# A change to a kernel

A Trainium2 kernel in raw Bass. Each change is traced through the code before it is run; then its result is given, and at the end why.

## The reference

~~~python
import numpy as np
import jax
import jax.numpy as jnp
def _softmax(x, axis=-1):
    return jax.nn.softmax(x, axis=axis)
def _gelu(x):
    return jax.nn.gelu(x, approximate=True)
def _silu(x):
    return jax.nn.silu(x)
def _sigmoid(x):
    return jax.nn.sigmoid(x)
def _layernorm(x, axis=-1, eps=1e-05):
    m = jnp.mean(x, axis=axis, keepdims=True)
    v = jnp.var(x, axis=axis, keepdims=True)
    return (x - m) / jnp.sqrt(v + eps)
def _scatter_add(tgt, idx, src, axis=0):
    return tgt.at[idx].add(src)
def _segment_sum(src, seg, n):
    return jax.ops.segment_sum(src, seg, n)
kernel_name = 'mk_adj_resnorm_d1_adj_r2_bf0363'
def setup_inputs(seed: int=0):
    np.random.seed(seed)
    _w = jnp.asarray
    def _rec_inputs():
        import jax
        import jax.numpy as jnp
        _gk = jax.random.key(seed)
        x = -0.000929 + 1 * jax.random.normal(jax.random.fold_in(_gk, 1), (8192, 128), jnp.float32)
        _a = jax.random.bernoulli(jax.random.fold_in(_gk, 2), 0.000244141, (8192, 8192))
        adj = _a.astype(jnp.int32)
        return (x, adj)
    x, adj = _rec_inputs()
    def _L0_gnn_setup():
        import jax, jax.numpy as jnp
        import numpy as np
        N = 4096
        D_IN = 128
        D_OUT = 128
        ALPHA = 0.2
        NEG = -9000000000000000.0
        key = jax.random.key(seed)
        k1, k2, k3, k4 = jax.random.split(key, 4)
        input = jax.random.normal(k1, (N, D_IN), dtype=jnp.float32)
        adj = jax.random.randint(k2, (N, N), 0, 2, dtype=jnp.int32)
        lim_w = 1.414 * np.sqrt(6.0 / (D_IN + D_OUT))
        W = jax.random.uniform(k3, (D_IN, D_OUT), jnp.float32, -lim_w, lim_w)
        lim_a = 1.414 * np.sqrt(6.0 / (2 * D_OUT + 1))
        a = jax.random.uniform(k4, (2 * D_OUT, 1), jnp.float32, -lim_a, lim_a)
        return {'input': input, 'adj': adj, 'W': W, 'a': a}
    _L0_gnn_all = _L0_gnn_setup()
    _L0_gnn_in = {k: v for k, v in _L0_gnn_all.items() if k in ('W', 'a')}
    del _L0_gnn_all
    return {'x': x, 'adj': adj, 'L0_gnn_W': _L0_gnn_in['W'], 'L0_gnn_a': _L0_gnn_in['a']}
def reference(x, adj, L0_gnn_W, L0_gnn_a):
    import jax
    import jax.numpy as jnp
    def _L0_gnn_ref(input, adj, W, a):
        import jax, jax.numpy as jnp
        import numpy as np
        N = 4096
        D_IN = 128
        D_OUT = 128
        ALPHA = 0.2
        NEG = -9000000000000000.0
        h = input @ W
        a1 = a[:D_OUT, 0]
        a2 = a[D_OUT:, 0]
        e = (h @ a1)[:, None] + (h @ a2)[None, :]
        e = jnp.where(e > 0, e, ALPHA * e)
        e = jnp.where(adj > 0, e, NEG)
        attention = jax.nn.softmax(e, axis=1)
        h_prime = attention @ h
        return jax.nn.elu(h_prime)
    x = _layernorm(x + _L0_gnn_ref(x, adj, L0_gnn_W, L0_gnn_a), axis=-1)
    return x
_drawn_inputs = setup_inputs
def setup_inputs(seed=0):
    import zlib
    import numpy as np
    out = dict(_drawn_inputs(seed))
    spreads = {}
    factors = {}
    for name, (base, spread) in spreads.items():
        noise = np.random.default_rng([zlib.crc32(name.encode()), seed]).standard_normal(out[name].shape)
        drawn = base * np.exp(spread * noise) if base else spread * noise
        out[name] = jnp.asarray(drawn.astype(out[name].dtype))
    for name, factor in factors.items():
        out[name] = (out[name] * factor).astype(out[name].dtype)
    return out
~~~

## The kernel

This version passes the check below. Parts that the changes do not touch are left out, as marked.

~~~python
from contextlib import ExitStack
import concourse.bass as bass
from concourse import mybir
SLOTS = 10
CHUNKS = 5
NEG = -9000000000000000.0
ALPHA = 0.2
EPS = 1e-5
class Steps:
    def __init__(self, eng, sem):
        self.eng, self.sem, self.n = eng, sem, 0
    def after(self, instruction):
        self.n += 1
        instruction.then_inc(self.sem, 1)
        self.eng.wait_ge(self.sem, self.n)
def hold(eng, sem, value, spare):
    eng.wait_ge(sem, value)
    eng.sem_inc(spare, 1)
def graph_attention(nc, x, adj, W, a, out):
    fp32, i32, u32, bf16 = mybir.dt.float32, mybir.dt.int32, mybir.dt.uint32, mybir.dt.bfloat16
    ACT, ALU, AX = mybir.ActivationFunctionType, mybir.AluOpType, mybir.AxisListType
    N, D = x.shape
    P = 128
    assert D == P and adj.shape[0] == N and adj.shape[1] == N
    TILES = N // P
    HALF = N // 2
    BITS = 8
    FOLD = HALF // BITS
    assert FOLD == 512
    PAIR = 2
    GROUPS = 2
    BODY = PAIR * GROUPS
    BODIES = TILES // BODY
    HALVES = 2 * BODY
    LOAD_SLOTS = 4
    LOW_ONE = 2.0 ** -133
    UNIT = 2.0 ** -23
    PEELS = 2
    EXP_BITS = 0x7f800000
    FIRST_EXP = 127 + 9
    COL_0 = FOLD * (FIRST_EXP + BITS - 1) + HALF
    NO_CODE = COL_0 - N - FOLD
    EDGES = CHUNKS * P // PAIR
    def pieces(t):
        for c in range(CHUNKS):
            lo, hi = max(c * P, t * EDGES), min((c + 1) * P, (t + 1) * EDGES)
            if lo < hi:
                yield c, lo - c * P, hi - c * P, lo - t * EDGES
    SPANS = [[piece[0] for piece in pieces(t)] for t in range(PAIR)]
    SPAN = len(SPANS[0])
    assert all(len(span) == SPAN for span in SPANS)
    CODES = 16
    SENT = CODES + 2
    ROW_COL, START_COL = CODES, CODES + 1
    adj_tiles = adj.rearrange("(t p) c -> t p c", p=P)
    out_tiles = out.rearrange("(t p) c -> p t c", p=P)
    x_tiles = x.rearrange("(t p) c -> p t c", p=P)
    with ExitStack() as stack:
        sb = lambda name, shape, dt: stack.enter_context(nc.sbuf_tensor(name, shape, dt))
        ps = lambda name, shape, dt: stack.enter_context(nc.psum_tensor(name, shape, dt))
        sem = lambda name: stack.enter_context(nc.semaphore(name))
        x_sb = sb("x_sb", [P, TILES, D], fp32)
        adj_sb = sb("adj_sb", [P, LOAD_SLOTS, HALF], i32)
        adj_low = adj_sb[:].bitcast(bf16).rearrange("p s (c two) -> p s c two", two=2)
# ... lines 65 to 67 left out
        bit_ident = sb("bit_ident", [P, BITS, P], bf16)
# ... lines 69 to 76 left out
        before = sb("before", [P, P], fp32)
# ... lines 78 to 92 left out
        minus_half = sb("minus_half", [P, PAIR], fp32)
# ... lines 94 to 140 left out
        empty_diag = sb("empty_diag", [P, GROUPS, PAIR, P], fp32)
        z_one = sb("z_one", [P, PAIR, D], fp32)
        z_exp = sb("z_exp", [P, GROUPS, PAIR, D], fp32)
        elu = sb("elu", [P, PAIR, D], fp32)
        stats = sb("stats", [P, PAIR, 6], fp32)
        mean_var = sb("mean_var", [P, GROUPS, PAIR, 2], fp32)
        var_eps = sb("var_eps", [P, PAIR], fp32)
        guess_i = sb("guess_i", [P, PAIR], i32)
        rstd = sb("rstd", [P, GROUPS, PAIR], fp32)
        scaled_mean = sb("scaled_mean", [P, PAIR], fp32)
        shift = sb("shift", [P, GROUPS, PAIR], fp32)
        late_var = sb("late_var", [P, GROUPS, PAIR], fp32)
        newton = sb("newton", [P, PAIR], fp32)
        newton2 = sb("newton2", [P, PAIR], fp32)
        n_bad_f = sb("n_bad_f", [P, 1], fp32)
        n_bad = sb("n_bad", [1, 1], i32)
        key = sb("key", [P, TILES], fp32)
        key_max = sb("key_max", [P, 1], fp32)
        this_key = sb("this_key", [1, 1], fp32)
        this_row = sb("this_row", [1, 1], i32)
        key_bc = sb("key_bc", [P, 1], fp32)
        adj_row = sb("adj_row", [TILES, P], i32)
        x_row = sb("x_row", [1, D], fp32)
        t_all = sb("t_all", [P, TILES], fp32)
        x_dot = sb("x_dot", [1, D], fp32)
# ... lines 166 to 185 left out
        r_out = sb("r_out", [1, D], fp32)
        fold = ps("fold", [P, LOAD_SLOTS, FOLD], fp32)
        small = ps("small", [P, 512], fp32)
        x_att_ps = ps("x_att_ps", [P, PAIR, 256], fp32)
        h_ps = ps("h_ps", [P, PAIR, 256], fp32)
        misc = ps("misc", [P, 512], fp32)
        starts_ps = misc[:, 160:160 + PAIR]
        edge_in_ps = small[:, 64:64 + CHUNKS * SENT].rearrange("p (c k) -> p c k", k=SENT)
        t_row_ps = misc[:, 192:192 + PAIR * SLOTS].rearrange("p (t k) -> p t k", k=SLOTS)
        share_ps = small[:, 256:256 + CHUNKS * SLOTS].rearrange("p (c k) -> p c k", k=SLOTS)
        x_loaded = [sem(f"x_loaded{q}") for q in range(4)]
        weights_loaded = sem("weights_loaded")
        loaded = [sem(f"loaded{s}") for s in range(LOAD_SLOTS)]
        gathered = [sem(f"gathered{g}") for g in range(GROUPS)]
        out_stored = sem("out_stored")
        x_again = sem("x_again")
        iotas_ready = sem("iotas_ready")
        v_const = sem("v_const")
        consts_ready = sem("consts_ready")
        w_turned = sem("w_turned")
        wt_ready = sem("wt_ready")
        wa_made = sem("wa_made")
        x_summed = sem("x_summed")
        x_mean_ready = sem("x_mean_ready")
        nb_cleared = sem("nb_cleared")
        squared = sem("squared")
        folded = sem("folded")
        picked = sem("picked")
        listed = sem("listed")
        v_step = sem("v_step")
# ... lines 216 to 257 left out
        sp_spare, pool_spare, act_spare, pe_spare, dve_spare = [
            sem(f"{e}_spare") for e in ("sp", "pool", "act", "pe", "dve")]
        def stage(i, g, k):
            j, place = i - (k - g + 1) // GROUPS, (g - k) % GROUPS
            return None if isinstance(j, int) and not 0 <= j < BODIES else (j, place)
        def steps(eng, step):
            for n in range(3 * GROUPS):
                step(n // GROUPS, n % GROUPS)
            with eng.Fori(3, BODIES - 1) as i:
                for g in range(GROUPS):
                    step(i, g)
        STORES = [(0, 12), (12, 24), (24, GROUPS * BODIES - 5)] + [(GROUPS * BODIES - k, GROUPS * BODIES - k + 1)
                                                                   for k in (5, 4, 3)]
        x_back = adj_sb[:, 2:4, :].bitcast(fp32).rearrange("p s (t c) -> p (s t) c", c=D)
        final = (BODIES - 1, GROUPS - 1)
        back1, back2, back3, back4, back5 = (stage(*final, k) for k in range(1, 6))
        is_final = lambda j, g: isinstance(j, int) and (j, g) == final
        is_late = lambda j, g: isinstance(j, int) and (j, g) in (back1, final)
        in_pair = lambda bank: bank.rearrange("p (t c) -> p t c", c=256)
        h_of = lambda j, g: in_pair(fold[:, g, :]) if is_late(j, g) else h_ps
        x_att_of = lambda j, g: in_pair(fold[:, 2, :]) if is_final(j, g) else x_att_ps
        tiles_of = lambda j, g: bass.ds(j * BODY + g * PAIR, PAIR)
        nb_of = lambda j, g: nb[:, GROUPS if is_final(j, g) else g, :, :]
        first = lambda j: isinstance(j, int) and j == 0
        count = lambda j, g: j * GROUPS + (g + 1)
        landings = lambda i, h: i * (16 * HALVES // LOAD_SLOTS) + 16 * (h // LOAD_SLOTS + 1)
        def edges_to_rows(eng, j, g):
            hold(eng, edge_in_ready, count(j, g), pool_spare if eng is nc.gpsimd else dve_spare)
            for t in range(PAIR):
                for k, c in enumerate(SPANS[t]):
                    last_one = eng.tensor_scalar(edge_row[:, g, t, k, :], row_iota[:, t * P:(t + 1) * P],
                                                 edge_in[:, c, ROW_COL:ROW_COL + 1], None, ALU.is_equal)
            last_one.then_inc(edge_row_made, 1)
        def spread_weights(eng, j, g):
            spare = pool_spare if eng is nc.gpsimd else dve_spare
            hold(eng, edge_w_ready, count(j, g), spare)
            if not (first(j) and g == 0):
                hold(eng, summed, count(j, g) - 1, spare)
            for t in range(PAIR):
                for k, c in enumerate(SPANS[t]):
                    if eng is nc.vector:
                        last_one = eng.tensor_scalar(spread[:, t, k, :], edge_row[:, g, t, k, :], edge_w[:, c:c + 1],
                                                     None, ALU.mult)
                if eng is nc.gpsimd:
                    mine = edge_w[:, SPANS[t][0]:SPANS[t][0] + SPAN]
                    last_one = eng.tensor_tensor(spread[:, t, :, :], edge_row[:, g, t, :, :],
                                                 mine.unsqueeze(2).to_broadcast([P, SPAN, P]), ALU.mult)
            last_one.then_inc(spread_ready, 1)
        with nc.Block() as block:
            @block.sync
            def _(sp):
                Q = TILES // 4
                def step(i, g):
                    for h in range(g * 2 * PAIR, (g + 1) * 2 * PAIR):
                        if not (first(i) and h < LOAD_SLOTS):
                            sp.wait_ge(squared, i * HALVES + (h + 1 - LOAD_SLOTS))
                            sp.wait_ge(folded, i * HALVES + (h + 1 - LOAD_SLOTS))
                        tile = adj_tiles[bass.ds(i * BODY + h // 2, 1), :, (h % 2) * HALF:(h % 2 + 1) * HALF]
                        nc.sync.dma_start(adj_sb[:, h % LOAD_SLOTS, :], tile.rearrange("o p c -> (o p) c")
                                          ).then_inc(loaded[h % LOAD_SLOTS], 16)
                    if first(i) and g == 0:
                        for q in range(4):
                            nc.sync.dma_start(x_sb[:, q * Q:(q + 1) * Q, :],
                                              x_tiles[:, q * Q:(q + 1) * Q, :]).then_inc(x_loaded[q], 16)
                steps(sp, step)
                step(*back1)
                step(*final)
                for lo, hi in STORES:
                    sp.wait_ge(scaled, hi)
                    nc.sync.dma_start(out_tiles[:, lo * PAIR:hi * PAIR, :], x_sb[:, lo * PAIR:hi * PAIR, :]
                                      ).then_inc(out_stored, 16)
                for k, (j, g) in enumerate((back1, final)):
                    sp.wait_ge(late_scaled, k + 1)
                    nc.sync.dma_start(out_tiles[:, tiles_of(j, g), :], x_sb[:, tiles_of(j, g), :]
                                      ).then_inc(out_stored, 16)
                sp.wait_ge(out_stored, 16 * (len(STORES) + 2))
                sp.wait_ge(n_bad_ready, 1)
                n = sp.value_load(n_bad[0:1, 0:1], min_val=0, max_val=N)
                with sp.If(n > 0):
                    nc.sync.dma_start(x_back, x_tiles).then_inc(x_again, 16)
                    sp.wait_ge(x_again, 16)
                    with sp.Fori(0, n) as r:
                        hold(sp, row_picked, r + 1, sp_spare)
                        row = sp.value_load(this_row[0:1, 0:1], min_val=0, max_val=N - 1)
                        nc.sync.dma_start(adj_row[:], adj[bass.ds(row, 1), :].rearrange(
                            "o (c q) -> (o c) q", q=P)).then_inc(row_loaded, 16)
                        nc.sync.dma_start(x_row[:], x[bass.ds(row, 1), :]).then_inc(row_loaded, 16)
                        hold(sp, row_done, r + 1, sp_spare)
                        nc.sync.dma_start(out[bass.ds(row, 1), :], r_out[:]).then_inc(row_stored, 16)
                        hold(sp, row_stored, (r + 1) * 16, sp_spare)
            @block.gpsimd
            def _(pool):
                nc.gpsimd.iota(offset[:], pattern=[[1, P]], base=0, channel_multiplier=-1).then_inc(iotas_ready, 1)
                nc.gpsimd.iota(half_base[:].rearrange("p (t h) s -> p t h s", h=2),
                               pattern=[[0, PAIR], [-HALF, 2], [0, 8]], base=HALF,
                               channel_multiplier=0).then_inc(iotas_ready, 1)
                nc.gpsimd.iota(col_int[:], pattern=[[1, FOLD]], base=-FOLD // 2, channel_multiplier=0
                               ).then_inc(iotas_ready, 1)
                nc.gpsimd.iota(row_id[:], pattern=[[P, TILES]], base=1, channel_multiplier=1).then_inc(iotas_ready, 1)
                nc.gpsimd.iota(edge_iota[:], pattern=[[EDGES, PAIR], [1, EDGES]], base=0, channel_multiplier=0
                               ).then_inc(iotas_ready, 1)
                nc.gpsimd.iota(edge_less_slot[:], pattern=[[P, CHUNKS], [-1, SLOTS]], base=0, channel_multiplier=1
                               ).then_inc(iotas_ready, 1)
                nc.gpsimd.iota(row_iota[:], pattern=[[1, PAIR * P]], base=1, channel_multiplier=0).then_inc(iotas_ready, 1)
                nc.gpsimd.memset(nb[:], 0.0).then_inc(nb_cleared, 1)
                pool.wait_ge(consts_ready, 1)
                pool.wait_ge(nb_cleared, 1)
                def norm_factors(j, g):
                    hold(pool, stats_ready, count(j, g), pool_spare)
                    if not first(j):
                        hold(pool, scaled, count(j, g) - GROUPS, pool_spare)
                    pool.sem_clear(p_step)
                    v = Steps(pool, p_step)
                    v.after(nc.gpsimd.tensor_tensor(var_eps[:], mean_var[:, g, :, 1], eps_all[:], ALU.add))
                    v.after(nc.gpsimd.tensor_tensor(rstd[:, g, :], var_eps[:], minus_half[:], ALU.pow))
                    v.after(nc.gpsimd.tensor_tensor(scaled_mean[:], mean_var[:, g, :, 0], rstd[:, g, :], ALU.mult))
                    nc.gpsimd.tensor_tensor(shift[:, g, :], scaled_mean[:], minus_one[:], ALU.mult
                                            ).then_inc(norm_ready, 1)
                def late_factors(j, g):
                    hold(pool, late_ready, g + 1, pool_spare)
                    nc.gpsimd.tensor_tensor(rstd[:, g, :], late_var[:, g, :], minus_half[:], ALU.pow
                                            ).then_inc(late_norm, 1)
                def mark_empty(j, g):
                    hold(pool, listed, count(j, g), pool_spare)
                    if not first(j):
                        hold(pool, summed, count(j, g) - GROUPS, pool_spare)
                    for t in range(PAIR):
                        last = nc.gpsimd.tensor_scalar(empty_diag[:, g, t, :], ident[:], found[:, t:t + 1], None,
                                                       ALU.is_gt)
                    last.then_inc(diag_made, 1)
                def tally(j, g):
                    tiles = bass.ds(j * BODY + g * PAIR, PAIR)
                    halves = bass.ds(j * HALVES + g * 2 * PAIR, 2 * PAIR)
                    hold(pool, squared, j * HALVES + (g + 1) * 2 * PAIR, pool_spare)
                    nc.gpsimd.tensor_copy(half_sum_all[:, halves], half_sum[:, g * 2 * PAIR:(g + 1) * 2 * PAIR]
                                          ).then_inc(sums_kept, 1)
                    hold(pool, routed, count(j, g), pool_spare)
                    nc.gpsimd.tensor_copy(counts_all[:, :, tiles], counts[:]).then_inc(tallied, 1)
                def gather(j, g):
                    hold(pool, indexed, count(j, g), pool_spare)
                    if not first(j) and not is_final(j, g):
                        hold(pool, summed, count(j, g) - GROUPS, pool_spare)
                    for c in range(CHUNKS):
                        nc.gpsimd.indirect_dma_start(
                            out=nb_of(j, g)[:, c, :], out_offset=None, in_=x[:, :],
                            in_offset=bass.IndirectOffsetOnAxis(ap=index[:, g, c:c + 1], axis=0),
                            bounds_check=N - 1, oob_is_err=False).then_inc(gathered[g], 16)
                def step(i, g):
                    p1, p2, p4 = (stage(i, g, k) for k in (1, 2, 4))
                    if p4:
                        norm_factors(*p4)
                    if p1:
                        mark_empty(*p1)
                        tally(*p1)
                        gather(*p1)
                    if p2:
                        spread_weights(nc.gpsimd, *p2)
                    if p1:
                        edges_to_rows(nc.gpsimd, *p1)
                steps(pool, step)
                step(*back1)
                norm_factors(*back4)
                mark_empty(*back1)
                tally(*back1)
                gather(*back1)
                edges_to_rows(nc.gpsimd, *back1)
                spread_weights(nc.gpsimd, *back2)
                tally(*final)
                gather(*final)
                mark_empty(*final)
                norm_factors(*back3)
                norm_factors(*back2)
                late_factors(*back1)
                late_factors(*final)
            @block.scalar
            def _(act):
                nc.scalar.dma_start(W_sb[:], W).then_inc(weights_loaded, 16)
                with nc.allow_non_contiguous_dma(reason="256 numbers, one per partition"):
                    nc.scalar.dma_start(a_sb[:, 0:1], a[D:2 * D, :]).then_inc(weights_loaded, 16)
                    nc.scalar.dma_start(a_sb[:, 1:2], a[0:D, :]).then_inc(weights_loaded, 16)
                act.wait_ge(w_turned, 1)
                nc.scalar.copy(WT_sb[:], misc[:, 0:P]).then_inc(wt_ready, 1)
                def square_half(i, g, q):
                    h = g * 2 * PAIR + q
                    act.wait_ge(loaded[h % LOAD_SLOTS], landings(i, h))
                    if not (first(i) and h < 2):
                        act.wait_ge(squared, i * HALVES + (h - 1))
                    if q == 0 and not first(i):
                        act.wait_ge(sums_kept, count(i, g) - GROUPS)
                    nc.scalar.activation(adj_squared[:, h % 2, :], adj_sb[:, h % LOAD_SLOTS, :], ACT.Square,
                                         accum_out=half_sum[:, h:h + 1]).then_inc(squared, 1)
                def exp_weights(j, g):
                    act.wait_ge(scored, count(j, g))
                    nc.scalar.activation(weight[:], score_e[:], ACT.Exp).then_inc(weighed, 1)
                def exp_elu(j, g):
                    act.wait_ge(h_made, count(j, g))
                    if not first(j):
                        act.wait_ge(h_read, count(j, g) - GROUPS)
                    nc.scalar.activation(z_exp[:, g, :, :], h_of(j, g)[:, :, 0:D], ACT.Exp).then_inc(elu_exp, 1)
                def copy_sums(j, g):
                    act.wait_ge(summed, count(j, g))
                    if not (first(j) and g == 0):
                        act.wait_ge(h_made, count(j, g) - 1)
                    nc.scalar.copy(x_att[:], x_att_of(j, g)[:, :, 0:P]).then_inc(x_att_ready, 1)
                def scale(j, g):
                    act.wait_ge(norm_ready, count(j, g))
                    for t in range(PAIR):
                        tile = j * BODY + g * PAIR + t
                        last = nc.scalar.activation(x_sb[:, bass.ds(tile, 1), :], x_sb[:, bass.ds(tile, 1), :], ACT.Identity,
                                                    bias=shift[:, g, t:t + 1], scale=rstd[:, g, t:t + 1])
                    last.then_inc(scaled, 1)
                def step(i, g):
                    now, p2, p3, p5 = (stage(i, g, k) for k in (0, 2, 3, 5))
                    if p5:
                        scale(*p5)
                    square_half(*now, 0)
                    square_half(*now, 1)
                    square_half(*now, 2)
                    if p3:
                        copy_sums(*p3)
                    if p2:
                        exp_weights(*p2)
                    square_half(*now, 3)
                    if p3:
                        exp_elu(*p3)
                steps(act, step)
                step(*back1)
                step(*final)
                scale(*back4)
                exp_weights(*back1)
                copy_sums(*back2)
                exp_elu(*back2)
                copy_sums(*back1)
                exp_elu(*back1)
                scale(*back3)
                exp_weights(*final)
                scale(*back2)
                copy_sums(*final)
                exp_elu(*final)
                act.wait_ge(n_bad_ready, 1)
                n = act.value_load(n_bad[0:1, 0:1], min_val=0, max_val=N)
                with act.If(n > 0):
                    with act.Fori(0, n) as r:
                        hold(act, row_to_act, r * 2 + 1, act_spare)
                        nc.scalar.activation(r_w[:], r_e[:], ACT.Exp, bias=r_negmax_bc[:, 0:1],
                                             accum_out=r_wsum[:]).then_inc(act_to_row, 1)
                        hold(act, row_to_act, r * 2 + 2, act_spare)
                        nc.scalar.activation(r_zexp[:], r_zneg[:], ACT.Exp).then_inc(act_to_row, 1)
            @block.tensor
            def _(pe):
                pe.wait_ge(weights_loaded, 48)
                pe.wait_ge(consts_ready, 1)
                nc.tensor.transpose(misc[:, 0:P], W_sb[:], ident[:]).then_inc(w_turned, 1)
                pe.wait_ge(wt_ready, 1)
                for k in range(2):
                    last = nc.tensor.matmul(misc[:, P + k * D:P + (k + 1) * D], a_bc[:, k, :], WT_sb[:],
                                            start=True, stop=True)
                last.then_inc(wa_made, 1)
                sums = h_ps[:].rearrange("p t c -> p (t c)")
                ROWS = 512 // D
                def sum_rows(lo, hi):
                    for t in range(lo, hi, ROWS):
                        if t % (TILES // 4) == 0:
                            pe.wait_ge(x_loaded[t // (TILES // 4)], 16)
                        last = nc.tensor.matmul(sums, ones[:], x_sb[:, t:t + ROWS, :].rearrange("p t c -> p (t c)"),
                                                start=t == 0, stop=t + ROWS == TILES)
                    if hi == TILES:
                        last.then_inc(x_summed, 1)
                def fold_half(i, g, q):
                    h = g * 2 * PAIR + q
                    pe.wait_ge(loaded[h % LOAD_SLOTS], landings(i, h))
                    if not (first(i) and h < LOAD_SLOTS):
                        pe.wait_ge(picked, i * HALVES + (h + 1 - LOAD_SLOTS))
                    nc.tensor.matmul(fold[:, h % LOAD_SLOTS, :], ident_bf[:], col_no[:], start=True, stop=False)
                    for b in range(BITS):
                        last = nc.tensor.matmul(fold[:, h % LOAD_SLOTS, :], bit_ident[:, b, :],
                                                adj_low[:, h % LOAD_SLOTS, b * FOLD:(b + 1) * FOLD, 0],
                                                start=False, stop=b == BITS - 1)
                    last.then_inc(folded, 1)
                def count_starts(j, g):
                    pe.wait_ge(listed, count(j, g))
                    nc.tensor.matmul(starts_ps, before[:], found, start=True, stop=True).then_inc(starts_made, 1)
                def fill_edges(j, g):
                    pe.wait_ge(routed, count(j, g))
                    for t in range(PAIR):
                        for c, lo, hi, e in pieces(t):
                            last = nc.tensor.matmul(edge_in_ps[lo:hi, c, :], row_edge[:, g, t, e:e + hi - lo],
                                                    sent[:, t, :], start=True, stop=True)
                    last.then_inc(edges_filled, 1)
                def send_scores(j, g):
                    pe.wait_ge(edge_row_made, count(j, g))
                    pe.wait_ge(t_ready, count(j, g))
                    for t in range(PAIR):
                        for k, c in enumerate(SPANS[t]):
                            last = nc.tensor.matmul(t_row_ps[:, t, :], edge_row[:, g, t, k, :], t_slot[:, c, :],
                                                    start=k == 0, stop=k == SPAN - 1)
                    last.then_inc(t_sent, 1)
                def send_shares(j, g):
                    pe.wait_ge(shared, count(j, g))
                    for t in range(PAIR):
                        for c, lo, hi, e in pieces(t):
                            last = nc.tensor.matmul(share_ps[lo:hi, c, :], row_edge[:, g, t, e:e + hi - lo],
                                                    share[:, t, :], start=True, stop=True)
                    last.then_inc(share_sent, 1)
                def sum_neighbours(j, g):
                    pe.wait_ge(spread_ready, count(j, g))
                    pe.wait_ge(diag_made, count(j, g))
                    if first(j) and g == 0:
                        pe.wait_ge(x_mean_ready, 1)
                    elif not is_final(j, g):
                        pe.wait_ge(x_att_ready, count(j, g) - 1)
                    for t in range(PAIR):
                        for k, c in enumerate(SPANS[t]):
                            nc.tensor.matmul(x_att_of(j, g)[:, t, 0:P], nb_of(j, g)[:, c, :], spread[:, t, k, :],
                                             start=k == 0, stop=False)
                        last = nc.tensor.matmul(x_att_of(j, g)[:, t, 0:P], x_mean_bc[:], empty_diag[:, g, t, :],
                                                start=False, stop=True)
                    last.then_inc(summed, 1)
                def times_W(j, g):
                    pe.wait_ge(x_att_ready, count(j, g))
                    if not (first(j) and g == 0) and not is_late(j, g):
                        pe.wait_ge(h_read, count(j, g) - 1)
                    for t in range(PAIR):
                        last = nc.tensor.matmul(h_of(j, g)[:, t, 0:D], x_att[:, t, :], W_sb[:], start=True, stop=True)
                    last.then_inc(h_made, 1)
                def step(i, g):
                    now, p1, p2, p3 = (stage(i, g, k) for k in range(4))
                    fold_half(*now, 0)
                    if p1:
                        count_starts(*p1)
                    fold_half(*now, 1)
                    if p3:
                        sum_neighbours(*p3)
                    if p1:
                        fill_edges(*p1)
                    if p2:
                        send_scores(*p2)
                    fold_half(*now, 2)
                    fold_half(*now, 3)
                    if p3:
                        times_W(*p3)
                    if p2:
                        send_shares(*p2)
                    if first(i):
                        sum_rows(g * TILES // GROUPS, (g + 1) * TILES // GROUPS)
                def keep_warm(products):
                    for _ in range(products):
                        nc.tensor.matmul(fold[:, 3, :], bit_ident[:, 0, :], adj_low[:, 0, 0:FOLD, 0],
                                         start=True, stop=True)
                steps(pe, step)
                step(*back1)
                step(*final)
                count_starts(*final)
                keep_warm(8)
                fill_edges(*final)
                send_scores(*back1)
                sum_neighbours(*back2)
                send_shares(*back1)
                times_W(*back2)
                sum_neighbours(*back1)
                times_W(*back1)
                keep_warm(8)
                send_scores(*final)
                keep_warm(8)
                send_shares(*final)
                pe.wait_ge(bad_counted, 1)
                nc.tensor.matmul(misc[0:1, 0:1], n_bad_f[:], ones[:, 0:1], start=True, stop=True
                                 ).then_inc(bad_summed, 1)
                keep_warm(4)
                sum_neighbours(*final)
                times_W(*final)
                pe.wait_ge(n_bad_ready, 1)
                n = pe.value_load(n_bad[0:1, 0:1], min_val=0, max_val=N)
                with pe.If(n > 0):
                    pe.wait_ge(x_again, 16)
                    with pe.Fori(0, n) as r:
                        hold(pe, row_to_pe, r * 6 + 1, pe_spare)
                        nc.tensor.transpose(misc[0:1, 0:P], key_max[:], ident[:]).then_inc(pe_to_row, 1)
                        hold(pe, row_picked, r + 1, pe_spare)
                        nc.tensor.matmul(misc[:, P:P + 1], ones[0:1, :], this_key[:], start=True, stop=True
                                         ).then_inc(pe_to_row, 1)
                        hold(pe, row_to_pe, r * 6 + 2, pe_spare)
                        nc.tensor.matmul(misc[:, P + 1:P + 2], ones[0:1, :], r_s[:], start=True, stop=True
                                         ).then_inc(pe_to_row, 1)
                        hold(pe, row_to_pe, r * 6 + 3, pe_spare)
                        nc.tensor.transpose(misc[:, 2 * P:2 * P + TILES], mask[:], ident[0:TILES, 0:TILES]
                                            ).then_inc(pe_to_row, 1)
                        hold(pe, row_to_pe, r * 6 + 4, pe_spare)
                        nc.tensor.transpose(misc[0:1, 0:P], r_max[:], ident[:]).then_inc(pe_to_row, 1)
                        hold(pe, row_to_pe, r * 6 + 5, pe_spare)
                        nc.tensor.matmul(misc[:, P:P + 1], ones[0:1, :], r_negmax[:], start=True, stop=True
# ... lines 649 to 660 left out
            def _(dve):
# ... lines 662 to 688 left out
                def own_scores(q):
                    dve.wait_ge(x_loaded[q], 16)
                    v.after(nc.vector.tensor_tensor(x_times_wa[:], x_sb[:, q * quarter:(q + 1) * quarter, :],
                                                    wa_bc[:, 1:2, :].to_broadcast([P, quarter, D]), ALU.mult))
                    v.after(nc.vector.reduce_sum(s_all[:, q * quarter:(q + 1) * quarter], x_times_wa[:], AX.X))
                def mean_row():
                    dve.wait_ge(x_summed, 1)
                    v.after(nc.vector.reduce_sum(x_sum[:], h_ps[:].rearrange("p t c -> p (t c)").rearrange(
                        "p (k d) -> p d k", d=D), AX.X))
                    nc.vector.tensor_scalar(x_mean_bc[:], x_sum[:], 1.0 / N, None, ALU.mult).then_inc(x_mean_ready, 1)
                v = None
                def pick(i, g, q):
                    h = g * 2 * PAIR + q
                    hold(dve, folded, i * HALVES + (h + 1), dve_spare)
                    nc.vector.max(top_map[:, q, :], fold[:, h % LOAD_SLOTS, :]).then_inc(picked, 1)
                def lists(j, g):
                    flat = [P, 2 * PAIR * 8]
                    dve.wait_ge(picked, j * HALVES + (g + 1) * 2 * PAIR)
                    v.after(nc.vector.tensor_scalar(top_int[:], top_map[:].rearrange("p q s -> p (q s)"),
                                                    1.0 / UNIT, float(FOLD // 2), ALU.mult, ALU.add))
# ... lines 709 to 768 left out
                def neighbour_scores(j, g):
                    dve.wait_ge(gathered[g], (j + 1) * (16 * CHUNKS))
                    for c in range(CHUNKS):
                        last = nc.vector.tensor_tensor_reduce(
                            out=dot[:, c, :], in0=nb_of(j, g)[:, c, :], in1=wa_bc[:, 0, :], scale=1.0, scalar=0.0,
                            op0=ALU.mult, op1=ALU.add, accum_out=t_edge[:, c:c + 1])
                    v.after(last)
                    nc.vector.tensor_tensor(t_slot[:], at_slot[:, g, :, :],
                                            t_edge[:].unsqueeze(2).to_broadcast([P, CHUNKS, SLOTS]),
                                            ALU.mult).then_inc(t_ready, 1)
                def scores(j, g):
# ... lines 780 to 788 left out
                    nc.vector.tensor_tensor(score_e[:], score_l[:],
                                            row_max[:].unsqueeze(2).to_broadcast(slots),
                                            ALU.subtract).then_inc(scored, 1)
                def weights(j, g):
                    dve.wait_ge(weighed, count(j, g))
                    v.after(nc.vector.reduce_sum(w_sum[:], weight[:], AX.X))
                    v.after(nc.vector.reciprocal(w_inv[:], w_sum[:]))
                    nc.vector.tensor_tensor(share[:], weight[:],
                                            w_inv[:].unsqueeze(2).to_broadcast([P, PAIR, SLOTS]),
                                            ALU.mult).then_inc(shared, 1)
                def edge_weights(j, g):
                    dve.wait_ge(share_sent, count(j, g))
                    if not (first(j) and g == 0):
                        dve.wait_ge(spread_ready, count(j, g) - 1)
                    v.after(nc.vector.tensor_tensor(own_share[:], share_ps, at_slot[:, g, :, :], ALU.mult))
                    nc.vector.reduce_sum(edge_w[:], own_share[:], AX.X).then_inc(edge_w_ready, 1)
                def finish(j, g):
# ... lines 806 to 815 left out
                    for t in range(PAIR):
                        tile = j * BODY + g * PAIR + t
                        last = nc.vector.bn_stats(stats[:, t, :], x_sb[:, bass.ds(tile, 1), :])
                    v.after(last)
                    for t in range(PAIR):
                        last = nc.vector.bn_aggr(mean_var[:, g, t, :], stats[:, t, :])
                    if not is_late(j, g):
                        last.then_inc(stats_ready, 1)
                        return
                    v.after(last)
                    nc.vector.tensor_scalar(late_var[:, g, :], mean_var[:, g, :, 1], EPS, None, ALU.add
                                            ).then_inc(late_ready, 1)
                def scale_late(j, g):
                    dve.wait_ge(late_norm, g + 1)
                    for t in range(PAIR):
                        tile = j * BODY + g * PAIR + t
                        last = nc.vector.tensor_scalar(x_sb[:, tile, :], x_sb[:, tile, :], mean_var[:, g, t, 0:1],
                                                       rstd[:, g, t:t + 1], ALU.subtract, ALU.mult)
                    last.then_inc(late_scaled, 1)
                def count_bad():
                    halves = half_sum_all[:].rearrange("p (t h) -> p t h", h=2)
                    tiles = "p (j t) -> p j t"
                    dve.wait_ge(sums_kept, BODIES * GROUPS)
                    dve.wait_ge(tallied, BODIES * GROUPS)
                    v.after(nc.vector.reduce_sum(expected[:], halves, AX.X))
                    for t in range(PAIR):
                        last = nc.vector.tensor_scalar(over[:].rearrange(tiles, t=PAIR)[:, :, t],
                                                       ends_all.rearrange(tiles, t=PAIR)[:, :, t],
                                                       float((t + 1) * EDGES), None, ALU.is_gt)
                    v.after(last)
                    v.after(nc.vector.tensor_tensor(short[:], found_all, expected[:], ALU.not_equal))
                    v.after(nc.vector.tensor_tensor(bad[:], short[:], over[:], ALU.max))
                    v.after(nc.vector.tensor_tensor(key[:], bad[:], row_id[:], ALU.mult))
                    nc.vector.reduce_sum(n_bad_f[:], bad[:], AX.X).then_inc(bad_counted, 1)
                def keep_count():
                    dve.wait_ge(bad_summed, 1)
                    nc.vector.tensor_copy(n_bad[:], misc[0:1, 0:1]).then_inc(n_bad_ready, 1)
                def fresh_steps():
                    nonlocal v
                    dve.sem_clear(v_step)
                    v = Steps(dve, v_step)
                def step(i, g):
                    now, p1, p2, p3, p4 = (stage(i, g, k) for k in range(5))
                    fresh_steps()
                    if p4:
                        finish(*p4)
                    if p1:
                        route(*p1)
                    if p2:
                        neighbour_scores(*p2)
                    pick(*now, 0)
                    if p1:
                        indices(*p1)
                    pick(*now, 1)
                    if p2:
                        scores(*p2)
                        weights(*p2)
                    pick(*now, 2)
                    pick(*now, 3)
                    lists(*now)
                    if p2:
                        edge_weights(*p2)
                    if first(i):
                        own_scores(2 * g)
                        own_scores(2 * g + 1)
                    if isinstance(i, int) and (i, g) == (1, 0):
                        mean_row()
                def norm(v, y, parts, var, var_e, guess, inv, t1, t2):
                    for part, st, mv in parts:
                        last = nc.vector.bn_stats(st, part)
# ... lines 886 to 908 left out
                spread_weights(nc.vector, *back1)
                dve.wait_ge(spread_ready, count(*back2))
                edges_to_rows(nc.vector, *final)
                fresh_steps()
# ... lines 913 to 927 left out
                with dve.If(n > 0):
# ... lines 929 to 934 left out
                    with dve.Fori(0, n) as r:
# ... lines 936 to 976 left out
                        nc.vector.tensor_scalar(r_out[:], r_y[:], mean_var[0:1, 0, 0, 0:1], rstd[0:1, 0, 0:1],
                                                ALU.subtract, ALU.mult).then_inc(row_done, 1)
                        hold(dve, row_stored, (r + 1) * 16, dve_spare)
_INS = ['x', 'adj', 'L0_gnn_W', 'L0_gnn_a']
_OUTS = [((8192, 128), 'float32')]
def kernel(**inputs):
# ... lines 983 to 988 left out
    for name in _INS:
        a = _np.ascontiguousarray(inputs[name])
        arrays[f"in_{name}"] = a
        args.append(nc.dram_tensor(f"in_{name}", a.shape, _mybir.dt.from_np(a.dtype), kind="ExternalInput").ap())
    for i, (shape, dtype) in enumerate(_OUTS):
        dt = _mybir.dt.from_np(_np.dtype(dtype))
        args.append(nc.dram_tensor(f"out_{i}", shape, dt, kind="ExternalOutput").ap())
# ... lines 996 to 999 left out
~~~

## The check

Each version is built for the chip and then run in the instruction-level simulator with its race detector on. The run must end, and the outputs must be finite and agree with the reference within bounds. A version can fail by a data race, a semaphore race, a deadlock, NaN or inf, wrong values, a read of memory that it has not written, or a refusal by the build. The simulator fills memory that was never written with NaN and refuses most reads of bytes that still belong to an earlier tile. The race detector takes semaphore waits and drains, with what follows from them, as order. Queue order serves between TensorE's matmuls and transposes, except in the row-tile case below; on another engine it does not order a compute instruction's write after an earlier compute instruction's read, whatever the distance. It also counts as data races, when nothing orders them, two engines on one PSUM bank and 32-partition quadrant, reads included; two matmuls from different row tiles of one tiling mode into one bank and quadrant; and two Pool instructions in which different Q7 cores both read or both write the same 16 partitions, the cores being counted from each operand's start partition. A wait on an engine's compute instruction covers its earlier compute instructions. Most reads of SBUF or PSUM bytes last written under another tensor's name are refused, padding included.

## Change 1, to the kernel above

~~~diff
--- before.py
+++ after.py
@@ -280,7 +280,9 @@
         nb_of = lambda j, g: nb[:, GROUPS if is_final(j, g) else g, :, :]
         first = lambda j: isinstance(j, int) and j == 0
         count = lambda j, g: j * GROUPS + (g + 1)
-        landings = lambda i, h: i * (16 * HALVES // LOAD_SLOTS) + 16 * (h // LOAD_SLOTS + 1)
+        first_part = lambda i, h: i * (16 * HALVES // LOAD_SLOTS) + 16 * (h // LOAD_SLOTS + 1)
+        is_last_half = lambda i, h: isinstance(i, int) and (i, h) == (BODIES - 1, HALVES - 1)
+        landings = lambda i, h: first_part(i, h) + (16 if is_last_half(i, h) else 0)
         def edges_to_rows(eng, j, g):
             hold(eng, edge_in_ready, count(j, g), pool_spare if eng is nc.gpsimd else dve_spare)
             for t in range(PAIR):
@@ -312,9 +314,13 @@
                         if not (first(i) and h < LOAD_SLOTS):
                             sp.wait_ge(squared, i * HALVES + (h + 1 - LOAD_SLOTS))
                             sp.wait_ge(folded, i * HALVES + (h + 1 - LOAD_SLOTS))
-                        tile = adj_tiles[bass.ds(i * BODY + h // 2, 1), :, (h % 2) * HALF:(h % 2 + 1) * HALF]
-                        nc.sync.dma_start(adj_sb[:, h % LOAD_SLOTS, :], tile.rearrange("o p c -> (o p) c")
-                                          ).then_inc(loaded[h % LOAD_SLOTS], 16)
+                        parts = 2 if is_final(i, g) and h == HALVES - 1 else 1
+                        size = HALF // parts
+                        for k in range(parts):
+                            lo = (h % 2) * HALF + k * size
+                            tile = adj_tiles[bass.ds(i * BODY + h // 2, 1), :, lo:lo + size]
+                            nc.sync.dma_start(adj_sb[:, h % LOAD_SLOTS, k * size:(k + 1) * size],
+                                              tile.rearrange("o p c -> (o p) c")).then_inc(loaded[h % LOAD_SLOTS], 16)
                     if first(i) and g == 0:
                         for q in range(4):
                             nc.sync.dma_start(x_sb[:, q * Q:(q + 1) * Q, :],
@@ -419,10 +425,10 @@
                 norm_factors(*back4)
                 mark_empty(*back1)
                 tally(*back1)
+                edges_to_rows(nc.gpsimd, *back1)
                 gather(*back1)
-                edges_to_rows(nc.gpsimd, *back1)
+                tally(*final)
                 spread_weights(nc.gpsimd, *back2)
-                tally(*final)
                 gather(*final)
                 mark_empty(*final)
                 norm_factors(*back3)
@@ -488,12 +494,12 @@
                 copy_sums(*back2)
                 exp_elu(*back2)
                 copy_sums(*back1)
-                exp_elu(*back1)
                 scale(*back3)
                 exp_weights(*final)
-                scale(*back2)
+                exp_elu(*back1)
                 copy_sums(*final)
                 exp_elu(*final)
+                scale(*back2)
                 act.wait_ge(n_bad_ready, 1)
                 n = act.value_load(n_bad[0:1, 0:1], min_val=0, max_val=N)
                 with act.If(n > 0):
@@ -525,11 +531,13 @@
                         last.then_inc(x_summed, 1)
                 def fold_half(i, g, q):
                     h = g * 2 * PAIR + q
-                    pe.wait_ge(loaded[h % LOAD_SLOTS], landings(i, h))
+                    pe.wait_ge(loaded[h % LOAD_SLOTS], first_part(i, h))
                     if not (first(i) and h < LOAD_SLOTS):
                         pe.wait_ge(picked, i * HALVES + (h + 1 - LOAD_SLOTS))
                     nc.tensor.matmul(fold[:, h % LOAD_SLOTS, :], ident_bf[:], col_no[:], start=True, stop=False)
                     for b in range(BITS):
+                        if is_last_half(i, h) and b == BITS // 2:
+                            pe.wait_ge(loaded[h % LOAD_SLOTS], landings(i, h))
                         last = nc.tensor.matmul(fold[:, h % LOAD_SLOTS, :], bit_ident[:, b, :],
                                                 adj_low[:, h % LOAD_SLOTS, b * FOLD:(b + 1) * FOLD, 0],
                                                 start=False, stop=b == BITS - 1)
@@ -607,18 +615,18 @@
                 steps(pe, step)
                 step(*back1)
                 step(*final)
+                keep_warm(11)
                 count_starts(*final)
-                keep_warm(8)
+                keep_warm(5)
                 fill_edges(*final)
                 send_scores(*back1)
                 sum_neighbours(*back2)
                 send_shares(*back1)
                 times_W(*back2)
                 sum_neighbours(*back1)
+                send_scores(*final)
                 times_W(*back1)
-                keep_warm(8)
-                send_scores(*final)
-                keep_warm(8)
+                keep_warm(4)
                 send_shares(*final)
                 pe.wait_ge(bad_counted, 1)
                 nc.tensor.matmul(misc[0:1, 0:1], n_bad_f[:], ones[:, 0:1], start=True, stop=True
~~~

### Trace

1. The hunks in order.
 - `landings` splits into `first_part`, `is_last_half` and `landings`, touching the targets on `loaded[3]`.
 - The SP load of the last half becomes two DMAs into `adj_sb` slot 3, both on `loaded[3]`.
 - In the Pool tail, `edges_to_rows(back1)` goes before `gather(back1)` and `tally(final)` before `spread_weights(back2)`.
 - In the ACT tail, `exp_elu(back1)` goes after `exp_weights(final)` and `scale(back2)` goes to the end.
 - `fold_half` waits for `first_part`, then for `landings` at b == 4 of the last half.
 - In the PE tail, `keep_warm(11)` goes before `count_starts(final)`, `send_scores(final)` before `times_W(back1)`, and the other warm-up counts change. Bank `fold[:, 3, :]` is touched.

2. Numbers: N = 8192, TILES = 64, HALF = 4096, BODY = 4, BODIES = 16, HALVES = 8, LOAD_SLOTS = 4. `first_part(i, h)` is i*32 + 16*(h//4 + 1). At i = 0, h = 3 it is 16; at i = 7, h = 7 it is 256; at i = 15, h = 7 it is 512. `landings(15, 7)` is 528. Inside a `Fori`, i is not an int, so `is_last_half` is False and ordinary targets are unchanged. Slot 3 receives 31 single loads (496), then two parts: 512 and 528 in total. The counts add up.

3. Operands of the split: size = 2048 int32. Part 0 covers slot columns 0..2047 and DRAM columns 4096..6143; part 1 covers 2048..4095 and 6144..8191. `b * FOLD` for b = 0..3 covers 0..2047, exactly part 0, and b = 4..7 covers part 1. Shapes and bounds agree. The ACT square reads the whole slot and waits for 528, the sum of everything, so that wait is sound.

4. Can PE's wait for 512 be met by anything other than part 0? SP's waits on `squared` and `folded` stand before the loop over k; between the two `dma_start(...).then_inc(loaded[h % LOAD_SLOTS], 16)` calls there is no wait. The earlier 31 loads have landed, because their half was squared and folded. At 496 both parts are therefore in flight on one semaphore.
 The Trainium skill (DMA: Bandwidth & Descriptors) says that a DMA's engines finish independently, that completion is not FIFO per issuing engine, and that two DMAs in flight sharing a semaphore let the later one's early increments fill the earlier one's count. Sixteen increments can thus come partly or wholly from part 1. `pe.wait_ge(loaded[3], 512)` then passes with part 0 not fully landed, and matmuls b = 0..3 read `adj_low` columns that part 0 may still be writing. No other wait on PE names part 0. This is a wait which different increments can meet.

5. Do the older shared semaphores show the same shape? `weights_loaded` is waited for at 48 of 48, `gathered[g]` at a full 16*CHUNKS per round, and `out_stored` at its total. Each is a wait for the sum, where the source of an increment does not matter. The new 512 is an intermediate target with the other DMA outstanding, so those uses do not excuse it.

6. Pool move: does `edges_to_rows(back1)` lose an order when it precedes `gather(back1)`? It rewrites `edge_row[:, 0]`, read by `spread_weights(back3)`. The gather's `summed` wait is now later, but `mark_empty(back1)` still stands in front and holds `summed` at `count(back1) - GROUPS`, which is back3. That closes it. Its own `edge_in_ready` comes from fill work that does not need `gather(back1)`: PE's `fill_edges(back1)` waits only for `routed`.

7. `tally(final)` before `spread_weights(back2)`: can this deadlock? It needs all halves squared, and `routed(final)`. PE reaches `count_starts(final)` after `step(*final)` without needing back2's spread. DVE's `edge_weights(back1)` waits for `spread_ready` of back2; whether `route(final)` precedes it lies in the left-out lines 886 to 908. The printed lines show no cycle.

8. ACT and PE tail: `exp_weights(final)` needs `scored(final)`, fed by `send_scores(final)`, which PE now issues before `times_W(back1)`. `times_W(back1)` needs `x_att_ready(back1)`, made earlier by `copy_sums(back1)`. Then `exp_elu(back1)` follows. `copy_sums(final)` waits for `h_made` of back1, so `x_att` is not overwritten early. DVE's placing of `finish(back1)` is left out. `scale(back2)` is the 30th scale; SP waits for `scaled` 30 only for its last regular store, and `norm_factors(back2)` needs only back4's scale. No printed cycle.

9. `keep_warm(11)` writes `fold[:, 3, :]`. Who last uses that bank? `fold_half(15, 1, 3)` writes half 7 there, and `pick(final, 3)` on DVE reads it by `nc.vector.max(top_map[:, q, :], fold[:, h % LOAD_SLOTS, :])`. Formerly `count_starts(final)` stood first, with `pe.wait_ge(listed, 32)`; `lists` waits for all four picks, which gave the order. Now, after `fold_half(final, 3)`, PE runs `times_W(back3)`, waiting for `x_att_ready` and `h_read` of earlier pairs, and `send_shares(back2)`, waiting for `shared(back2)`. DVE signals `shared` in `weights(*p2)`, before `pick(*now, 2)` and `pick(*now, 3)`. So no PE wait covers the pick of half 7, and the first warm-up matmul can overwrite the bank while, or before, DVE reads it. This is a PSUM data race and bank conflict as well.
 The other `keep_warm` calls come after `listed`, and bank 3 is not used by `h_of` or `x_att_of`, so they are clear.

10. Weighing. Two faults are visible. The shared `loaded[3]` with the intermediate target 512 is reached first, at the start of the last `fold_half`; it is unordered on every schedule because nothing separates the two DMAs. The bank 3 overwrite by `keep_warm(11)` follows a little later on PE, and would be met if the two same-queue DMAs were taken as ordered. The forecast is a failure, most probably first as a semaphore race on `loaded[3]`, with the data race on `fold` bank 3 next.

Verdict before the run: it fails with a semaphore race (chance of passing: 4 in 100).

### Result

The version failed with a semaphore race.

~~~text
SemaphoreRace: PE (I-2046) waits for semaphore $108 loaded3 >= 512, which can be met by SP (I-230) (incremented it to 512) and also by SP (I-231) (incremented it to 528): on hardware the wait may pass after either.
~~~

## Trying a fix

Step 4 found it: the wait of `fold_half` for `first_part(15, 7)` = 512 on `loaded3` can be met by either part, I-230 (to 512) or I-231 (to 528). The second part needs a semaphore of its own. Step 9's bank 3 fault is mended too, by a wait on `picked` before `keep_warm(11)`.

~~~diff
--- before.py
+++ after.py
@@ -197,4 +197,5 @@
         weights_loaded = sem("weights_loaded")
         loaded = [sem(f"loaded{s}") for s in range(LOAD_SLOTS)]
+        last_part_loaded = sem("last_part_loaded")
         gathered = [sem(f"gathered{g}") for g in range(GROUPS)]
         out_stored = sem("out_stored")
@@ -283,5 +284,4 @@
         first_part = lambda i, h: i * (16 * HALVES // LOAD_SLOTS) + 16 * (h // LOAD_SLOTS + 1)
         is_last_half = lambda i, h: isinstance(i, int) and (i, h) == (BODIES - 1, HALVES - 1)
-        landings = lambda i, h: first_part(i, h) + (16 if is_last_half(i, h) else 0)
         def edges_to_rows(eng, j, g):
             hold(eng, edge_in_ready, count(j, g), pool_spare if eng is nc.gpsimd else dve_spare)
@@ -320,6 +320,7 @@
                             lo = (h % 2) * HALF + k * size
                             tile = adj_tiles[bass.ds(i * BODY + h // 2, 1), :, lo:lo + size]
+                            landed = last_part_loaded if k else loaded[h % LOAD_SLOTS]
                             nc.sync.dma_start(adj_sb[:, h % LOAD_SLOTS, k * size:(k + 1) * size],
-                                              tile.rearrange("o p c -> (o p) c")).then_inc(loaded[h % LOAD_SLOTS], 16)
+                                              tile.rearrange("o p c -> (o p) c")).then_inc(landed, 16)
                     if first(i) and g == 0:
                         for q in range(4):
@@ -446,5 +447,7 @@
                 def square_half(i, g, q):
                     h = g * 2 * PAIR + q
-                    act.wait_ge(loaded[h % LOAD_SLOTS], landings(i, h))
+                    act.wait_ge(loaded[h % LOAD_SLOTS], first_part(i, h))
+                    if is_last_half(i, h):
+                        act.wait_ge(last_part_loaded, 16)
                     if not (first(i) and h < 2):
                         act.wait_ge(squared, i * HALVES + (h - 1))
@@ -538,5 +541,5 @@
                     for b in range(BITS):
                         if is_last_half(i, h) and b == BITS // 2:
-                            pe.wait_ge(loaded[h % LOAD_SLOTS], landings(i, h))
+                            pe.wait_ge(last_part_loaded, 16)
                         last = nc.tensor.matmul(fold[:, h % LOAD_SLOTS, :], bit_ident[:, b, :],
                                                 adj_low[:, h % LOAD_SLOTS, b * FOLD:(b + 1) * FOLD, 0],
@@ -616,4 +619,5 @@
                 step(*back1)
                 step(*final)
+                pe.wait_ge(picked, BODIES * HALVES)
                 keep_warm(11)
                 count_starts(*final)
~~~

Slot 3 gets 32 increments of 16 on `loaded3`, so only the first part can reach 512; the second alone raises the new semaphore to 16, for which PE and ACT both wait. The wait for 128 on `picked` orders the warm-up after DVE's last read of bank 3, and those picks need nothing later from PE. The remaining risk is a hidden cycle with the left-out DVE tail, since `times_W(back1)` and `exp_elu(back1)` moved later. Chance of passing: 83 in 100.

The patched version failed with a data race.

~~~text
RaceCondition: Single-core race (core 0)
WRITE(rstd) without proper synchronization with prior op READ(rstd) which is Activation instruction #287, but this WRITE is only synchronized with Activation instructions through #286.
Prior Instruction I-1216 : ACT Activation wait:S[norm_ready]>=30 out=[dt.float32@x_sb_set+7424:[[8192, 128], [1, 128]]] in=[dt.float32@x_sb_set+7424:[[8192, 128], [1, 128]], dt.float32@shift_set+2:[[4, 128], [1, 1]], dt.float32@rstd_set+2:[[4, 128], [1, 1]], 0] func=ActivationFunctionType.Identity 
Current Instruction I-891 :  PL TensorTensor out=[dt.float32@rstd_set+2:[[4, 128], [1, 2]]] in=[dt.float32@late_var_set+2:[[4, 128], [1, 2]], dt.float32@minus_half_set:[[2, 128], [1, 2]]] op=AluOpType.pow  update:S[late_norm]++1
~~~

### A second try, on top of the first

The first fault is gone; another that it hid now shows. `late_factors(final)` on Pool writes `rstd[:, 1, :]` (I-891), while `scale(back2)` on ACT, the instruction with `norm_ready` >= 30 (I-1216, Activation #287), still reads it; the write is ordered only behind Activation #286. With final = (15, 1), back2 is (14, 1), so both use g = 1. Before the change `scale(back2)` stood ahead of `exp_elu(final)`, so what followed that exponential also covered the scale. Moving it to the end of the ACT tail removed that order. `late_factors` waits only for `late_ready`. A repair has to supply Pool with a wait for `scaled` at 30, the same count rule that `norm_factors` uses. This keeps the moved line, and gives back1 its 29.

~~~diff
--- before.py
+++ after.py
@@ -383,4 +383,5 @@
                 def late_factors(j, g):
                     hold(pool, late_ready, g + 1, pool_spare)
+                    hold(pool, scaled, count(j, g) - GROUPS, pool_spare)
                     nc.gpsimd.tensor_tensor(rstd[:, g, :], late_var[:, g, :], minus_half[:], ALU.pow
                                             ).then_inc(late_norm, 1)
~~~

`scaled` reaches 30 only when `scale(back2)` has ended, so the write of `rstd[:, 1, :]` comes after both tile reads. No cycle shows: that scale needs `norm_ready` 30, which Pool signals in `norm_factors(back2)` before `late_factors`, and `scale(back3)` gives 29 earlier still. The write of `mean_var` in `finish(final)` precedes the reported one and raised nothing. What remains is whatever the left-out DVE lines do after `late_norm`. Chance of passing: 90 in 100.

The patched version passed the check.

The run confirms that no fault is left that the check can find; the patched version was not run on a chip. The patch cures both reported faults and keeps the two-part load and the moved lines. The wait on `picked` gives up the overlap of `keep_warm(11)` with DVE's last picks; it was in both runs, so no run tested the bank 3 fault alone. The hold that `late_factors(back1)` also gets was not tested alone either. Neither repair was the only one, though the tries say "needs" and "has to": SP could also have waited for the first part before it issued the second, and `scale(back2)` could have gone back ahead of `exp_elu(final)`.

## Why change 1 failed

The deciding rule for the load is the message's, and the Trainium skill (DMA: Bandwidth & Descriptors) gives its hardware ground, as step 4 tells. In the kernel before the change, one DMA filled each slot, and the next load into it waited for `squared` and `folded`.

The second fault has its own rule: a write on one engine must be ordered after another engine's last read of the same bytes, by a wait that covers that read. Before the change the place of the scale in ACT's queue supplied this, because a later ACT instruction, `exp_elu(final)`, was waited for. The wait itself is not among the printed lines of `finish`; the message bears it out, since Activation #286 is the last one ahead of `scale(back2)`.

A chip could be harmed: matmuls b = 0..3 could read columns of part 0 that had not landed, and `scale(back2)` could read an `rstd` meant for the final pair. Not run on a chip.

The trace in hindsight. Steps 2 to 4 decided it.

Step 4's "or wholly" goes too far for a chip. Both parts span 128 partitions and are issued on SP, so each runs on all 16 engines, and an engine's increment lands only after its earlier writes. The sixteen can come partly from part 1, which is enough for the race, but not all from it.

Step 9's second fault, `keep_warm(11)` on `fold[:, 3, :]`, was not reached by the first run, and both tries carried a wait against it, so no run shows it.

Step 8 looked at `scale(back2)` for cycles and for SP's stores, but not for who rewrites `rstd` after it. `late_factors(final)` does, and the first try's run reported that race.

Steps 7 and 8 left DVE's tail order open on left-out lines. The patched version keeps the Pool, ACT and PE moves and its run ends, so in the simulator they make no deadlock.

To carry over. When one load is split into two DMAs, check whether any wait asks for less than the sum on a semaphore that both increment while both are in flight; a part that is awaited alone needs its own semaphore, or the other DMA must be ordered after that wait or after the increments that it counts. When a reading instruction is moved later in its queue, check which writers relied on its old place.
